# A change to a kernel

A Trainium2 kernel in raw Bass. Each change is traced through the code before it is run; then its result is given, and at the end why.

## The inputs

From the reference program:

~~~python
kernel_name = 'mk_metaformer_d2_conv_nchw128_r4_e8d652'
~~~

The reference program's inputs, by name, type and shape:

~~~text
x: float32 [8, 32, 64, 64]
L0_conv_w1_real: float32 [32, 32, 32, 32]
L0_conv_w1_imag: float32 [32, 32, 32, 32]
L0_conv_w2_real: float32 [32, 32, 32, 32]
L0_conv_w2_imag: float32 [32, 32, 32, 32]
L0_ffn_gate_w: float32 [16, 32]
L0_ffn_gate_b: float32 [16]
L0_ffn_weight1: float32 [16, 33, 128]
L0_ffn_weight2: float32 [16, 129, 32]
L1_conv_w_d: float32 [32, 32, 9]
L1_conv_b_d: float32 [32]
L1_conv_w_u: float32 [32, 32, 9]
L1_conv_b_u: float32 [32]
L1_conv_w_r: float32 [32, 32, 9]
L1_conv_b_r: float32 [32]
L1_conv_w_l: float32 [32, 32, 9]
L1_conv_b_l: float32 [32]
L1_ffn_gate_w: float32 [16, 32]
L1_ffn_gate_b: float32 [16]
L1_ffn_weight1: float32 [16, 33, 128]
L1_ffn_weight2: float32 [16, 129, 32]
~~~

## The kernel

This version passes the check below. Parts that the changes do not touch are left out, as marked.

~~~python
from contextlib import ExitStack
import numpy as np
import concourse.bass as bass
from concourse import mybir
B, C, H, W = 8, 32, 64, 64
P = 128
BL, BH = P // C, B * C // P
TOK = H * W
KY = W // 2
NE, NHID = 16, 128
Q = 4
HO = H // Q
TAPS = 9
NT = TOK // P
BANK = 512
NW = 4
WRUN = W // NW
MO = P // 2
CHAINS = ((0, 4), (4, 8))
OC = P // 2
SEEDS = ((0, 1), (1, 2))
KYC = 4
NCH = KY // KYC
X8 = H // 2 // Q
WCOLS = 2 * X8 * KYC * 2 * C
NF = BH * TOK
LN_C_EPS, LN_T_EPS = (1e-6, 1e-6), 1e-5
MASKED = -3.0e38
F32 = mybir.dt.float32
BF16 = mybir.dt.bfloat16
ALU = mybir.AluOpType
ACT = mybir.ActivationFunctionType
AX_X = mybir.AxisListType.X
def build_kernel(nc, x_in, dft, wspec, conv_w, conv_b, gate_w, gate_b, w1, w2, b2, own, out):
    with ExitStack() as ctx:
        def sb(name, shape, dt=F32):
            return ctx.enter_context(nc.sbuf_tensor(name, shape, dt))
        def sem(name):
            return ctx.enter_context(nc.semaphore(name))
        RA, RB, RCD = sb("RA", [P, NF]), sb("RB", [P, NF]), sb("RCD", [P, 2 * NF])
        RC, RD = RCD[:, 0:NF], RCD[:, NF:2 * NF]
        RE = sb("RE", [P, 3 * WCOLS])
        PS = ctx.enter_context(nc.psum_tensor("PS", [P, 8, BANK], F32))
# ... lines 44 to 47 left out
        convb_sb = sb("convb_sb", [P, 4])
        gate_sb = sb("gate_sb", [P, 2, BL * NE])
        proj = sb("proj", [P, 2, P + BL * NE])
        gateb_sb = sb("gateb_sb", [P, 2])
        w1_sb = sb("w1_sb", [C + 1, NE, NHID])
        w2_sb, b2_sb = sb("w2_sb", [P, 2, NE, C]), sb("b2_sb", [C, 2, NE])
        eps_sb = sb("eps_sb", [P, 2])
        sums, std, rstd = sb("sums", [P, 256]), sb("std", [P, 256]), sb("rstd", [P, 256])
        cand, top8 = sb("cand", [P, 4 * 8]), sb("top8", [P, 8])
        negmax, expsum, rsum = sb("negmax", [P, 1]), sb("expsum", [P, 1]), sb("rsum", [P, 1])
        ones = sb("ones", [1, C])
        rs_row, rs_rep = sb("rs_row", [1, P]), sb("rs_rep", [C, P])
        pooled = sb("pooled", [C + 1, B, NE])
        hid = sb("hid", [P, NE, B])
        eout = sb("eout", [C, B, NE])
        espread = sb("espread", [P, B, C])
        warm = sb("warm", [P, P], BF16)
        s_x = [sem(f"x_loaded{i}") for i in range(8)]
        s_dft, s_par = sem("dft_loaded"), sem("params_loaded")
        s_w1 = [sem(f"w1_loaded{i}") for i in range(2)]
        s_wc = [sem(f"wspec_loaded{i}") for i in range(3)]
        s_xr = sem("x_reloaded")
        s_set, s_zero = sem("memsets_done"), sem("xb_zeroed")
        s_gp, s_gpc = sem("gate_projected"), sem("gate_copied")
        s_cen, s_sq, s_sum = sem("ln_centred"), sem("squared"), sem("summed")
        s_xc, s_sqp = sem("centred_copied"), sem("squared_pool")
        s_std, s_rec, s_nrm = sem("std_ready"), sem("rstd_ready"), sem("ln_normed")
        s_full, s_da, s_dd = sem("group_full"), sem("group_drained_act"), sem("group_drained_dve")
        s_f2, s_xba, s_xbd = sem("spectrum_full"), sem("xb_written_act"), sem("xb_written_dve")
        s_mix, s_ma, s_md = sem("mixed"), sem("mix_drained_act"), sem("mix_drained_dve")
        s_t0, s_t1 = sem("products_re_turned"), sem("products_im_turned")
        s_tmp, s_comb = sem("products_im_copied"), sem("products_combined")
        s_tf, s_td = sem("turned_full"), sem("turned_drained")
        s_df, s_dr = sem("dft_h_full"), sem("dft_h_drained")
        s_if1, s_res = sem("image_full"), sem("residual_added")
        s_pr, s_lg = sem("projected"), sem("logits_scaled")
        s_ld, s_pm = sem("logits_drained"), sem("top8_of_quarter")
        s_mx, s_nm, s_rep = sem("top8_found"), sem("negmax_ready"), sem("top8_replaced")
        s_exp, s_rs, s_msk = sem("exps_ready"), sem("rsum_ready"), sem("weights_masked")
        s_ord = sem("weights_ordered")
        s_wt, s_wtd = sem("weights_turned"), sem("weights_scaled")
        s_rt, s_rr = sem("rsum_turned"), sem("rsum_row_copied")
        s_rb, s_rp = sem("rsum_spread"), sem("rsum_rep_copied")
        s_pl, s_pc = sem("pooled_full"), sem("pooled_copied")
        s_h, s_g = sem("hidden_full"), sem("gelu_done")
        s_o, s_ob = sem("experts_full"), sem("experts_biased")
        s_ot, s_os = sem("experts_turned"), sem("experts_spread")
        s_sc, s_ad = sem("scatter_full"), sem("scatter_added")
        s_ff, s_fd = sem("follower_full"), sem("follower_drained")
        s_st, s_cv = sem("state_ready"), sem("conv_ready")
        s_seed, s_arc, s_pad = sem("bias_in_bank"), sem("row_archived"), sem("state_zeroed")
        s_bits, s_arl = sem("banks_written"), sem("last_rows_archived")
        s_ph = [sem(f"columns_in{j}") for j in range(Q)]
        s_php = [sem(f"columns_in_pool{j}") for j in range(Q)]
        s_co = [sem(f"conv_out{i}") for i in range(NW)]
        s_cop = sem("conv_out_pool")
        s_x3, s_x3d, s_out = sem("conv_added_pool"), sem("conv_added_dve"), sem("stored")
        N_SET, N_PAR = 5, 7
        def blk(region, n):
            return region[:, n * P:(n + 1) * P]
        def banks(b0, nb):
            return PS[:, b0:b0 + nb, :].rearrange("p k c -> p (k c)")
        XB = RB[:, :].rearrange("p (s x z r q b) -> p s x z r q b", s=2, x=X8, z=2 * KYC, r=2, q=Q)
        Z = RCD[:, :].rearrange("p (c x w n) -> p c x w n", c=NCH, x=X8, w=2)
        V = RA[:, :].rearrange("p (c x a r n) -> p c x a r n", c=NCH, x=X8, a=2, r=2)
        V_of_b = RA[:, :].rearrange("p (c m b) -> p c m b", c=NCH, b=B)
        WR = RE[:, :].rearrange("p (s a x y n) -> p s a x y n", s=3, a=2, x=X8, y=KYC)
        imtmp = RE[:, 0:2 * 1024].rearrange("p (s n) -> p s n", s=2)
        square = RE[:, 2 * WCOLS:3 * WCOLS].rearrange("p (s n) -> p s n", s=2)
        LT = RD[:, 0:TOK].rearrange("p (t h n) -> p t h n", h=BH, t=NT)
        L = (RB[:, 0:TOK], RC[:, 0:TOK])
        L2, E = RD[:, 0:TOK], RD[:, TOK:2 * TOK]
        WTOK = RE[:, 0:WCOLS].rearrange("p (t n) -> p t n", t=NT)
        XW = RD.rearrange("p (i b o v) -> p i b o v", i=Q, b=B, o=HO)
        XV = RE[:, 0:NF].rearrange("p (j b o v) -> p j b o v", j=Q, b=B, o=HO)
        XF = RB[:, :].rearrange("p (v j b o) -> p (v j) b o", v=HO, j=Q, b=B)
        CO = RD.rearrange("p (k i w t o) -> p k i w t o", k=NW, i=Q, w=WRUN, t=BH)
        X3 = RA[:, :].rearrange("p (k t i w o) -> p k t i w o", k=NW, t=BH, i=Q, w=WRUN)
        state = RE[:, 2 * WCOLS + 3072:2 * WCOLS + 3072 + 4 * B * (HO + 2)].rearrange(
            "p (s b v) -> p s b v", s=4, b=B)
        def by_run(ap, k):
            return ap.rearrange("p (o i w) -> p i w o", o=HO, i=Q)[:, :, W - WRUN * (k + 1):W - WRUN * k, :]
        G_T1 = 0
        G_LT = (8, 12)
        LN0, EX0 = (0, 16), (8, 24)
        POOL_GROUPS = (1, 3, 5)
        LNS, EXS = (0, 13), (8, 21)
        def slot(j):
            return banks(2 * (j % 4), 2)
        def wait_drained(eng, j):
            eng.wait_ge(s_da, j // 2 + 1)
            if j >= 1:
                eng.wait_ge(s_dd, (j + 1) // 2)
        def wait_one_drained(eng, j):
            eng.wait_ge(s_dd if j % 2 else s_da, j // 2 + 1)
        def turn_slot(g):
            return banks(2 * (g % 2), 2)
        def dft_slot(g):
            return banks(4 + 2 * (g % 2), 2)
        def f1_pairs(g, i):
            o = RC.rearrange("p (t k r h) -> p t h r k", t=BH, k=KY, r=2)[:, g // 4, 16 * (g % 4):16 * (g % 4) + 16]
            return [(o, i.rearrange("p (h r k) -> p h r k", r=2, k=KY))]
        def t1_pairs(j):
            g = j - G_T1
            return [(RA[:, 1024 * g:1024 * g + 1024], slot(j))]
        def xb_pairs(c, first):
            pairs = []
            for bl in (first, first + 1):
                for q in range(Q):
                    i = PS[C * bl:C * bl + C, 2 * (c % 2):2 * (c % 2) + 2, :].rearrange(
                        "p h (z q r x) -> p q h z r x", q=Q, r=2, x=X8)
                    o = XB[C * q:C * q + C, c % 2, :, :, :, q].rearrange("p x z r (h b) -> p b h z r x", h=BH)
                    pairs.append((o[:, bl], i[:, q]))
            return pairs
        def z_bank(c, k):
            return RCD[:, 2048 * c + BANK * k:2048 * c + BANK * (k + 1)]
        def t2_pairs(c):
            pairs = []
            for bh in range(BH):
                o = RB[:, :].rearrange("p (t k b o) -> p t b k o", t=BH, k=KY, b=BL)[:, bh, :, KYC * c:KYC * c + KYC]
                i = turn_slot(c)[:, BANK * bh:BANK * (bh + 1)].rearrange("p (b y o) -> p b y o", b=BL, y=KYC)
                pairs.append((o, i))
            return pairs
        def if2_pairs(g):
            o = RD.rearrange("p (t h r k) -> p t k r h", t=BH, h=H, r=2)[:, g % 2, 8 * (g // 2):8 * (g // 2) + 8]
            return [(o, dft_slot(g).rearrange("p (k r h) -> p k r h", k=8, r=2))]
        def t3_pairs(g):
            return [(RB[:, 1024 * g:1024 * g + 1024], turn_slot(g))]
        def xw_pairs(g, i):
            i = i.rearrange("p (b o i v) -> p i b o v", b=BL, o=4, i=Q)
            return [(XW[:, k, :, 4 * (g % 4):4 * (g % 4) + 4, :].rearrange("p (b t) o v -> p t b o v", t=BH)[:, g // 4],
                     i[:, k]) for k in range(Q)]
        FED = (5, 9)
        def ln_slot(g):
            return banks(2 * (g % 4), 2)
        def lt_pair(l, j):
            g = j - G_LT[l]
            if l == 0:
                return L[0][:, 1024 * g:1024 * g + 1024], slot(j)
            return by_run(L[1], g), slot(j).rearrange("p (i w o) -> p i w o", i=Q, w=WRUN)
        def part(x, l, g):
            if l == 0:
                return x[:, 1024 * g:1024 * g + 1024]
            return x.rearrange("p (h w) -> p h w", w=W)[:, :, W - WRUN * (g + 1):W - WRUN * g]
        CW = (E, RC[:, TOK:2 * TOK])
        def centred(l, g):
            return RB[:, 1024 * (7 - g):1024 * (8 - g)] if l else RA[:, 1024 * g:1024 * g + 1024]
        def row_count(s, t):
            return 127 * (s // 2) + 63 * (s % 2) + t + 1
        def state_count(s, t, c):
            return len(CHAINS) * (row_count(s, t) - 1) + c + 1
        def seed_of(c):
            return next(i for i, (c0, c1) in enumerate(SEEDS) if c0 <= c < c1)
        def state_slot(s, u):
            return (u + 3 * (s % 2)) % 4
        def conv_bank(s, u, c):
            b0, b1 = CHAINS[c]
            c0, c1 = SEEDS[seed_of(c)]
            bank = 2 * c0 + (s + u + 1) % 2 * (c1 - c0) + c - c0
            return PS[:, bank, 0:(b1 - b0) * HO].rearrange("p (b v) -> p b v", v=HO)
        def archive_row(eng, s, q, u):
            eng.wait_ge(s_st, state_count(s, Q * q + u, len(CHAINS) - 1))
            return row_at(DST[s], s, q, u), state[:, state_slot(s, u), :, 1:1 + HO]
        def row_at(image, s, q, u):
            if s % 2:
                q, u = HO - 1 - q, Q - 1 - u
            if image is XF:
                return XF[:, Q * q + u]
            if image is XW:
                return XW[:, u, :, q, :]
            return XV[:, u, :, :, q]
        SRC, DST = (XW, XW, XV, XF), (XW, XW, XF, XF)
        MOVED = (5, 5, 4, 2)
        def on_pool(n, m):
            return m == 3 or (m == 2 and n % 2 == 0)
        def wait_columns(eng, j):
            share = sum(on_pool(j, i) for i in range(Q))
            eng.wait_ge(s_ph[j], 16 * (Q * len(MOVED) - share))
            eng.wait_ge(s_php[j], 16 * share)
        def move_rows(eng, n, mine, sems):
            o1 = HO - sum(MOVED[:n])
            o0 = o1 - MOVED[n]
            eng.wait_ge(s_arc, 63 + 63 - Q * o0)
            for j in range(Q):
                for i in range(Q):
                    if mine(j, i):
                        eng.dma_start(XV[C * i:C * i + C, j, :, o0:o1, :],
                                      XW[C * j:C * j + C, i, :, o0:o1, :]).then_inc(sems[j], 16)
        def move_columns(eng, v0, v1, mine, done):
            k = NW - 1 - v0 // (HO // NW)
            w0 = Q * v0 % WRUN
            eng.wait_ge(s_arl, 63 - Q * v0)
            for i in range(Q):
                for bl in range(BL):
                    if mine(i, bl):
                        eng.dma_start(CO[C * bl:C * bl + C, k, i, w0:w0 + Q * (v1 - v0)],
                                      XF[C * i:C * i + C, Q * v0:Q * v1, BH * bl:BH * bl + BH, :]
                                      ).then_inc(done, 16)
        def add_conv(eng, k, bh, done):
            eng.tensor_tensor(X3[:, k, bh], CO[:, k, :, :, bh], by_run(RC[:, TOK * bh:TOK * (bh + 1)], k),
                              ALU.add).then_inc(done, 1)
        block = ctx.enter_context(nc.Block())
        @block.sync
        def _(sp):
            for g in range(8):
                sp.dma_start(RA[:, 1024 * g:1024 * g + 1024], x_in[:, 1024 * g:1024 * g + 1024]).then_inc(s_x[g], 16)
            for c in range(2):
                sp.dma_start(RE[:, WCOLS * c:WCOLS * (c + 1)], wspec[c]).then_inc(s_wc[c], 16)
            for o, i in ((conv_sb, conv_w), (convb_sb, conv_b), (gate_sb, gate_w), (gateb_sb, gate_b),
                         (w2_sb, w2), (b2_sb, b2), (own_sb, own)):
                sp.dma_start(o[:], i).then_inc(s_par, 16)
            sp.dma_start(w1_sb[:], w1[0]).then_inc(s_w1[0], 16)
            for c in range(2, NCH):
                if c == 2:
                    sp.wait_ge(s_sum, 8)
                else:
                    sp.wait_ge(s_mix, 4 * (c - 2))
                sp.dma_start(RE[:, WCOLS * (c % 3):WCOLS * (c % 3 + 1)], wspec[c]).then_inc(s_wc[c % 3], 16)
            sp.wait_ge(s_t0, NCH)
            sp.wait_ge(s_t1, NCH)
            sp.dma_start(RC, x_in).then_inc(s_xr, 16)
            sp.wait_ge(s_h, 1)
            sp.dma_start(w1_sb[:], w1[1]).then_inc(s_w1[1], 16)
            for n in range(len(MOVED)):
                move_rows(sp, n, lambda j, i: n < len(MOVED) - 1 or not on_pool(j, i), s_ph)
            for k in range(3):
                move_columns(sp, 12 - 4 * k, 16 - 4 * k, lambda i, bl: True, s_co[k])
            move_columns(sp, 0, 4, lambda i, bl: not on_pool(i, bl), s_co[3])
            for i in range(2 * NW):
                halves = out.rearrange("p (k t a n) -> p k a t n", k=NW, t=BH, a=2)
                done = RA[:, :].rearrange("p (k t a n) -> p k a t n", k=NW, t=BH, a=2)
                sp.wait_ge(s_ad, 16 + 2 * (i + 1))
                sp.dma_start(halves[:, i // 2, i % 2], done[:, i // 2, i % 2]).then_inc(s_out, 16)
            sp.wait_ge(s_out, 16 * 2 * NW)
        @block.gpsimd
        def _(pool):
            pool.memset(RB[:, :], 0.0).then_inc(s_zero, 1)
            def squares(l):
                for g in POOL_GROUPS:
                    pool.wait_ge(s_xc, 8 * l + g + 1)
                    pool.wait_ge(s_sum, EX0[l] + g - 1)
                    xc = centred(l, g)
                    pool.tensor_tensor(square[:, 1, 0:1024], xc, xc, ALU.mult).then_inc(s_sqp, 1)
            squares(0)
            pool.memset(state, 0.0).then_inc(s_pad, 1)
            def archive(s, q, u):
                o, i = archive_row(pool, s, q, u)
                pool.tensor_copy(o, i).then_inc(s_arc, 1)
            for s in range(3):
                if s == 2:
                    move_rows(pool, len(MOVED) - 1, on_pool, s_php)
                    wait_columns(pool, 0)
                    pool.tensor_copy(XF[:, 0], XV[:, 0, :, :, 0])
                for r in range(1, H):
                    archive(s, r // Q, r % Q)
            for k in range(NW - 2):
                pool.wait_ge(s_co[k], 16 * Q * BL)
                for bh in range(BH):
                    add_conv(pool, k, bh, s_x3)
            move_columns(pool, 0, 4, on_pool, s_cop)
            squares(1)
        @block.tensor
        def _(pe):
            def group(j, ins, rhs):
                for n, lhs in enumerate(ins):
                    if rhs is None:
                        m = pe.transpose(blk(slot(j), n), lhs, ident)
                    else:
                        m = pe.matmul(blk(slot(j), n), lhs, rhs, start=True, stop=True)
                m.then_inc(s_full, 1)
            def centre_group(ln, g):
                if ln == 0:
                    pe.wait_ge(s_x[g], 16)
                else:
                    pe.wait_ge(s_ad, 2 * g + 2 if g < 2 else 16)
                if g >= 4:
                    pe.wait_ge(s_fd, 8 * ln + g - 3)
                for n in range(8):
                    if ln == 0:
                        src = blk(RA, 8 * g + n)
                    else:
                        first = 1024 * g + BANK * (n // Q)
                        src = RC[:, first + n % Q:first + BANK:Q]
                    m = pe.matmul(blk(ln_slot(g), n), src, centre, start=True, stop=True)
                m.then_inc(s_cen, 1)
            def norm_tokens(ln, follow):
                def follower(g):
                    pe.wait_ge(s_nrm, 8 * ln + g + 1)
                    follow(g).then_inc(s_ff, 1)
                if ln == 1:
                    follower(0)
                for g in range(2 * ln, 4):
                    centre_group(ln, g)
                for g in range(ln, 8):
                    follower(g)
                    if 1 <= g < 5:
                        centre_group(ln, g + 3)
            def keep_warm(bank, n):
                for _ in range(n):
                    pe.matmul(PS[:, bank, 0:P], warm[:, :], warm[:, :], start=True, stop=True)
# ... lines 348 to 350 left out
            def dft_w(g):
                for n in range(8):
                    m = pe.matmul(blk(ln_slot(g), n), blk(RD, 8 * g + n), fwd_w, start=True, stop=True)
                return m
# ... lines 355 to 357 left out
            for l in range(2):
                m = pe.matmul(PS[:, 6 + l, 0:BL * NE], centre, gate_sb[:, l, :], start=True, stop=True)
            m.then_inc(s_gp, 1)
            for g in range(8):
# ... lines 362 to 366 left out
            def spectrum(c):
# ... lines 368 to 371 left out
                if c >= 2:
                    pe.wait_ge(s_xbd, c - 1)
                    pe.wait_ge(s_xba, c - 1)
                for bh in range(BH):
                    for y in range(KYC):
                        m = pe.matmul(blk(PS[:, 2 * (c % 2) + bh, :], y), blk(RA, bh * KY + c * KYC + y), fwd_h,
                                      start=True, stop=True)
                m.then_inc(s_f2, 1)
            def mix(c):
# ... lines 381 to 383 left out
                for k in range(4):
                    if c >= 1:
                        pe.wait_ge(s_md if k < 2 else s_ma, 2 * (c - 1) + k % 2 + 1)
                    for n in range(8):
                        x, y = divmod(8 * k + n, KYC)
# ... lines 389 to 401 left out
            for c in range(NCH):
                if c == 0:
                    pe.wait_ge(s_xbd, NCH)
                    pe.wait_ge(s_xba, NCH)
                pe.wait_ge(s_md, 2 * NCH if c else 2)
                pe.wait_ge(s_ma, 2 * NCH if c else 2)
                for w, full, read in ((1, s_t1, s_tmp), (0, s_t0, s_comb)):
                    if c >= 2:
# ... lines 410 to 414 left out
            def turn(g, ins):
                for n, lhs in enumerate(ins):
                    m = pe.transpose(blk(turn_slot(g), n), lhs, ident)
                m.then_inc(s_tf, 1)
            def turn_spectrum(c):
                pe.wait_ge(s_comb, max(c + 1, NCH - 1))
                if c >= 2:
                    pe.wait_ge(s_td, c - 1)
                turn(c, [V_of_b[:, c, :, b] for b in range(B)])
            def dft_h(g):
                pe.wait_ge(s_td, 2 * (g // 2) + 2)
                if g >= 2:
                    pe.wait_ge(s_dr, g - 1)
                for n in range(8):
                    m = pe.matmul(blk(dft_slot(g), n), blk(RB, KY * (g % 2) + 8 * (g // 2) + n), inv_h,
                                  start=True, stop=True)
                m.then_inc(s_df, 1)
# ... lines 432 to 440 left out
            def turn_image(g):
                if g == 0:
                    pe.wait_ge(s_dr, 7)
                if g == 4:
                    pe.wait_ge(s_dr, 8)
                pe.wait_ge(s_td, 8 + max(g - 1, 0))
                turn(g, [blk(RD, 8 * g + n) for n in range(8)])
            def dft_w_back(g):
                pe.wait_ge(s_td, 8 + g + 1)
                if g < 2:
                    pe.wait_ge(s_dr, 7 + g)
                else:
                    pe.wait_ge(s_res, g - 1)
                for n in range(8):
                    m = pe.matmul(blk(dft_slot(g), n), blk(RB, 8 * g + n), inv_w, start=True, stop=True)
                m.then_inc(s_if1, 1)
            turn_image(0)
            turn_image(1)
            for g in range(8):
                dft_w_back(g)
                if g + 2 < 8:
                    turn_image(g + 2)
            def experts(l):
                if l == 0:
                    pe.wait_ge(s_gpc, 2)
                    pe.wait_ge(s_res, 6)
                    keep_warm(0, 16)
                    pe.wait_ge(s_res, 8)
                if l == 1:
                    pe.wait_ge(s_st, state_count(3, H - 1, len(CHAINS) - 1))
                for g in range(8):
                    if l == 1:
                        if g < 4:
                            pe.wait_ge(s_x3, 2 * (g // 2) + 2)
                        else:
                            pe.wait_ge(s_x3d, g - 3)
                    if g >= 2:
                        pe.wait_ge(s_xc, 8 * l + g - 1)
                    for n in range(8):
                        t, bh = 8 * (g // 2) + n, g % 2
                        src = blk(RC, bh * NT + t) if l == 0 else blk(RA, 8 * g + n)
                        m = pe.matmul(PS[:, 4 * (g % 2) + n // 2, 192 * (n % 2):192 * (n % 2) + 192], src,
                                      proj[:, l, :], start=True, stop=True)
                    m.then_inc(s_pr, 1)
                for g in range(4):
                    pe.wait_ge(s_lg, 8 * l + 2 * g + 2)
                    if g % 2 == 0:
                        pe.wait_ge(s_xc, 8 * l + 7 + g // 2)
                    group(G_LT[l] + g, [LT[:, 8 * g + n].rearrange("p h n -> p (h n)") for n in range(8)], None)
                pe.wait_ge(s_ld, 4 * l + 4)
                keep_warm(0, 110)
                pe.wait_ge(s_rs, l + 1)
                pe.transpose(PS[0:1, 6, 0:P], rsum[:, :], ident).then_inc(s_rt, 1)
                def pool_tokens(g):
                    pe.wait_ge(s_wtd, 4 * l + g + 1)
                    for t in range(8 * g, 8 * g + 8):
                        for bh in range(BH):
                            xc = blk(centred(l, 2 * (t // 8) + bh), t % 8)
                            for a in range(2):
                                own_rows = slice(MO * a, MO * (a + 1))
                                own_cols = slice(MO * bh + 2 * NE * a, MO * bh + 2 * NE * (a + 1))
                                m = pe.matmul(PS[own_rows, 4 + bh, own_cols], xc[:, own_rows], WTOK[:, t, own_cols],
                                              start=(t == 0), stop=(t == NT - 1))
                    return m
                for g in range(4):
                    pe.wait_ge(s_ord if l else s_msk, g + 1)
                    if g >= 2:
                        pe.wait_ge(s_wtd, 4 * l + g - 1)
                    for n in range(8):
                        m = pe.transpose(blk(banks(2 * (g % 2), 2), n), blk(CW[l], 8 * g + n), ident)
                    m.then_inc(s_wt, 1)
                    if g < 2:
                        keep_warm(7, 14)
                    if g == 1 + 2 * l:
                        pe.wait_ge(s_rr, l + 1)
                        pe.matmul(PS[0:C, 7, 0:P], ones[:, :], rs_row[:, :], start=True, stop=True).then_inc(s_rb, 1)
                    if g >= 1:
                        pool_tokens(g - 1)
# ... lines 519 to 521 left out
                pe.wait_ge(s_w1[l], 16)
                for e in range(NE):
                    for a in range(2):
                        units = slice(MO * a, MO * (a + 1))
# ... lines 526 to 529 left out
                pe.wait_ge(s_g, l + 1)
                for e in range(NE):
                    m = pe.matmul(PS[0:C, 7, B * e:B * e + B], w2_sb[:, l, e, :], hid[:, e, :], start=True, stop=True)
                m.then_inc(s_o, 1)
# ... lines 534 to 539 left out
                for k in range(16):
                    if k >= 4:
                        pe.wait_ge(s_ad, 16 * l + k - 3)
                    if l == 0:
                        bh, ch = divmod(k, 8)
                    else:
                        ch, bh = divmod(k, 2)
                    rhs = CW[l][:, ch * BANK:(ch + 1) * BANK]
                    pe.matmul(PS[:, 4 + k % 4, :], espread[:, BL * bh:BL * bh + BL, :].rearrange("p b o -> p (b o)"), rhs,
                              start=True, stop=True).then_inc(s_sc, 1)
                    if l == 0 and k in FED:
                        centre_group(1, FED.index(k))
            experts(0)
            def turn_rows(g):
                for n in range(8):
                    bl, hb = divmod(n, 2)
                    m = pe.transpose(blk(ln_slot(g), n), blk(RA, 8 * g + BL * hb + bl), ident)
                return m
            norm_tokens(1, turn_rows)
# ... lines 559 to 564 left out
                def step(q, u):
                    for c, (b0, b1) in enumerate(CHAINS):
                        pe.wait_ge(s_st, state_count(s, Q * q + u - 1, c))
                        if c == SEEDS[seed_of(c)][0]:
                            pe.wait_ge(s_seed, len(SEEDS) * (63 * s + Q * q + u - 1) + seed_of(c) + 1)
                        for d in range(3):
                            prev = state[:, state_slot(s, u - 1), b0:b1, d:d + HO]
                            for o in range(0, P, OC):
                                m = pe.matmul(conv_bank(s, u, c)[o:o + OC], conv_sb[:, s, d, o:o + OC], prev,
                                              start=False, stop=(d == 2), skip_group_check=True)
                        m.then_inc(s_cv, 1)
# ... lines 576 to 579 left out
        def _(act):
            act.dma_start(dft_sb[:], dft).then_inc(s_dft, 16)
            def root(n, first, width, eps):
                act.wait_ge(s_sum, n + 1)
                act.activation(std[:, first:first + width], sums[:, first:first + width], ACT.Sqrt, bias=eps,
                               scale=1.0 / C).then_inc(s_std, 1)
            def norm_tokens(ln, pairs):
                def drain_follower(g):
                    act.wait_ge(s_ff, 8 * ln + g + 1)
                    for o, i in pairs(g, ln_slot(g)):
                        m = act.copy(o, i)
                    m.then_inc(s_fd, 1)
                for g in range(8):
# ... lines 593 to 597 left out
                    if LN0[ln] + g >= 2:
                        act.wait_ge(s_sum, LN0[ln] + g - 1)
                    act.activation(square[:, g % 2, 0:1024], ln_slot(g), ACT.Square).then_inc(s_sq, 1)
                    if ln == 1 and g < 2:
                        root(LN0[1] + g, 32 * g, 32, eps_sb[:, 0:1])
# ... lines 603 to 607 left out
            def drain(j, pairs):
                act.wait_ge(s_full, j + 1)
                for o, i in pairs(j):
                    m = act.copy(o, i)
                m.then_inc(s_da, 1)
# ... lines 613 to 616 left out
            def spread(c):
                act.wait_ge(s_f2, c + 1)
                if c == 0:
                    act.wait_ge(s_zero, 1)
                if c >= 2:
                    act.wait_ge(s_mix, 4 * (c - 1))
                for o, i in xb_pairs(c, 2):
                    m = act.copy(o, i)
                m.then_inc(s_xba, 1)
# ... lines 626 to 643 left out
            def experts(l):
                for g in range(8):
                    act.wait_ge(s_pr, 8 * l + g + 1)
                    xc = PS[:, 4 * (g % 2):4 * (g % 2) + 4, 0:384].rearrange("p k (j n) -> p k j n", j=2)[:, :, :, 0:P]
                    t0, bh = 8 * (g // 2), g % 2
                    raw = PS[:, 4 * (g % 2):4 * (g % 2) + 4, 0:384].rearrange("p k (j n) -> p k j n", j=2)[:, :, :, P:]
                    act.copy(LT[:, t0:t0 + 8, bh, :].rearrange("p (k j) n -> p k j n", j=2), raw)
                    if g not in POOL_GROUPS:
                        act.wait_ge(s_sum, EX0[l] + g - 1)
                        act.activation(square[:, g % 2, 0:1024].rearrange("p (k j n) -> p k j n", k=4, j=2), xc,
                                       ACT.Square).then_inc(s_sq, 1)
                    act.copy(centred(l, g).rearrange("p (k j n) -> p k j n", k=4, j=2), xc).then_inc(s_xc, 1)
                    if g >= 1:
                        root(EX0[l] + g - 1, 32 * (g - 1), 32, eps_sb[:, 1:2])
                root(EX0[l] + 7, 224, 32, eps_sb[:, 1:2])
                for j in range(G_LT[l], G_LT[l] + 4):
                    act.wait_ge(s_full, j + 1)
# ... lines 661 to 664 left out
                if l == 1:
                    for k in range(NW):
                        act.wait_ge(s_msk, 4 + k + 1)
                        act.copy(CW[1][:, 1024 * k:1024 * k + 1024].rearrange("p (i w o) -> p i w o", i=Q, w=WRUN),
                                 by_run(E, k)).then_inc(s_ord, 1)
                        if k == 0:
                            act.wait_ge(s_rt, l + 1)
                            act.copy(rs_row[:, :], PS[0:1, 6, 0:P]).then_inc(s_rr, 1)
                else:
                    act.wait_ge(s_rt, l + 1)
                    act.copy(rs_row[:, :], PS[0:1, 6, 0:P]).then_inc(s_rr, 1)
# ... lines 676 to 682 left out
            def seed(s, u, i):
                c0, c1 = SEEDS[i]
                n = (CHAINS[c0][1] - CHAINS[c0][0]) * HO
                first = 2 * c0 + (s + u + 1) % 2 * (c1 - c0)
                banks_of = PS[:, first:first + c1 - c0, 0:n]
                act.copy(banks_of, convb_sb[:, s:s + 1].unsqueeze(2).to_broadcast([P, c1 - c0, n])).then_inc(s_seed, 1)
            act.wait_ge(s_bits, 1)
            for u in (1, 2):
                for i in range(len(SEEDS)):
                    seed(0, u, i)
            for s in range(4):
                def step(q, u, after):
                    if after < 4:
                        for i, (c0, c1) in enumerate(SEEDS):
                            act.wait_ge(s_st, state_count(s, Q * q + u, c1 - 1))
                            seed(after, u if after == s else u - 1, i)
                    if s == 3:
                        o, i = archive_row(act, s, q, u)
                        act.copy(o, i).then_inc(s_arl, 1)
                for r in range(1, H):
                    step(r // Q, r % Q, s if r < H - 2 else s + 1)
            experts(1)
        @block.vector
        def _(dve):
# ... lines 707 to 711 left out
            def norm_tokens(ln):
                def total(g):
                    dve.wait_ge(s_sq, LNS[ln] + g + 1)
                    dve.tensor_reduce(sums[:, 32 * g:32 * g + 32],
                                      square[:, g % 2, 0:1024].rearrange("p (a c) -> p a c", c=C), AX_X,
                                      ALU.add).then_inc(s_sum, 1)
                def norm(g):
                    r = rstd[:, 32 * g:32 * g + 32]
                    dve.wait_ge(s_std, LN0[ln] + g + 1)
                    dve.reciprocal(r, std[:, 32 * g:32 * g + 32]).then_inc(s_rec, 1)
                    dve.wait_ge(s_rec, LN0[ln] + g + 1)
                    if ln == 0:
                        m = dve.tensor_tensor(RD[:, 1024 * g:1024 * g + 1024].rearrange("p (a c) -> p a c", c=C),
                                              ln_slot(g).rearrange("p (a c) -> p a c", c=C),
                                              r.unsqueeze(2).to_broadcast([P, 32, C]), ALU.mult)
                    else:
                        for hb in range(2):
                            k = slice(BANK * hb, BANK * (hb + 1))
                            m = dve.tensor_tensor(
                                RA[:, 1024 * g:1024 * g + 1024][:, k].rearrange("p (b j c) -> p j b c", b=BL, j=Q),
                                ln_slot(g)[:, k].rearrange("p (j b c) -> p j b c", b=BL, j=Q),
                                r[:, 16 * hb:16 * hb + 16].rearrange("p (j b) -> p j b", b=BL).unsqueeze(3)
                                .to_broadcast([P, Q, BL, C]), ALU.mult)
                    m.then_inc(s_nrm, 1)
                def add_experts(first, last):
                    for k in range(first, last):
                        x2 = RC[:, BANK * k:BANK * (k + 1)]
                        dve.wait_ge(s_sc, k + 1)
                        dve.tensor_tensor(x2, PS[:, 4 + k % 4, :], x2, ALU.add).then_inc(s_ad, 1)
                if ln == 0:
# ... lines 742 to 747 left out
                    norm(2)
                else:
                    add_experts(0, FED[0] + 1)
                    total(0)
# ... lines 752 to 763 left out
            def drain(j, pairs):
                dve.wait_ge(s_full, j + 1)
                for o, i in pairs(j):
                    m = dve.tensor_copy(o, i)
                m.then_inc(s_dd, 1)
            norm_tokens(0)
            dve.wait_ge(s_gp, 1)
            dve.tensor_copy(proj[:, :, P:], PS[:, 6:8, 0:BL * NE]).then_inc(s_gpc, 1)
            for j in range(G_T1 + 1, G_T1 + 8, 2):
                drain(j, t1_pairs)
            def spread(c):
                dve.wait_ge(s_f2, c + 1)
                if c == 0:
                    dve.wait_ge(s_zero, 1)
                if c >= 2:
                    dve.wait_ge(s_mix, 4 * (c - 1))
                for o, i in xb_pairs(c, 0):
                    m = dve.tensor_copy(o, i)
                m.then_inc(s_xbd, 1)
            spread(0)
            for c in range(NCH):
                if c + 1 < NCH:
                    spread(c + 1)
                for k in (0, 1):
                    dve.wait_ge(s_mix, 4 * c + k + 1)
                    dve.tensor_copy(z_bank(c, k), PS[:, 4 + k, :]).then_inc(s_md, 1)
            dve.tensor_copy(proj[:, :, 0:P], centre.unsqueeze(1).to_broadcast([P, 2, P])).then_inc(s_gpc, 1)
            for c in range(NCH):
                dve.wait_ge(s_t0, c + 1)
                dve.wait_ge(s_tmp, c + 1)
                by_re = banks(4 * (c % 2), 2).rearrange("p (x a r n) -> p x a r n", x=X8, a=2, r=2)
                by_im = imtmp[:, c % 2, :].rearrange("p (x a r n) -> p x a r n", x=X8, a=2, r=2)
                dve.tensor_tensor(V[:, c, :, :, 0, :], by_re[:, :, :, 0, :], by_im[:, :, :, 1, :], ALU.subtract)
                dve.tensor_tensor(V[:, c, :, :, 1, :], by_re[:, :, :, 1, :], by_im[:, :, :, 0, :],
                                  ALU.add).then_inc(s_comb, 1)
            for g in range(8):
                dve.wait_ge(s_df, g + 1)
                for o, i in if2_pairs(g):
                    m = dve.tensor_copy(o, i)
                m.then_inc(s_dr, 1)
            dve.wait_ge(s_xr, 16)
            for g in range(8):
                dve.wait_ge(s_if1, g + 1)
                x1 = RC[:, 1024 * g:1024 * g + 1024]
                dve.tensor_tensor(x1, dft_slot(g), x1, ALU.add).then_inc(s_res, 1)
            def experts(l):
                def total(g):
                    if g in POOL_GROUPS:
                        dve.wait_ge(s_sqp, 3 * l + g // 2 + 1)
                    else:
                        dve.wait_ge(s_sq, EXS[l] + (g + 1) // 2 + 1)
                    dve.tensor_reduce(sums[:, 32 * g:32 * g + 32],
                                      square[:, g % 2, 0:1024].rearrange("p (a c) -> p a c", c=C), AX_X,
                                      ALU.add).then_inc(s_sum, 1)
                def scale(g):
                    t0, bh = 8 * (g // 2), g % 2
                    r = rstd[:, :].rearrange("p (t h b) -> p h t b", h=BH, b=BL)[:, bh, t0:t0 + 8, :]
                    dve.wait_ge(s_std, EX0[l] + g + 1)
                    dve.reciprocal(r, std[:, 32 * g:32 * g + 32].rearrange("p (t b) -> p t b", b=BL)
                                   ).then_inc(s_rec, 1)
                    dve.wait_ge(s_rec, EX0[l] + g + 1)
                    lt = LT[:, t0:t0 + 8, bh, :].rearrange("p t (b e) -> p t b e", e=NE)
                    dve.tensor_tensor(lt, lt, r.unsqueeze(3).to_broadcast([P, 8, BL, NE]), ALU.mult).then_inc(s_lg, 1)
                if l == 1:
                    dve.wait_ge(s_co[NW - 2], 16 * Q * BL)
                    add_conv(dve, NW - 2, 0, s_x3d)
                    add_conv(dve, NW - 2, 1, s_x3d)
                total(0)
                for g in range(8):
                    if g < 7:
                        total(g + 1)
                    scale(g)
                    if l == 1 and g == 2:
                        share = sum(on_pool(i, bl) for i in range(Q) for bl in range(BL))
                        dve.wait_ge(s_cop, 16 * share)
                        dve.wait_ge(s_co[NW - 1], 16 * (Q * BL - share))
                        add_conv(dve, NW - 1, 0, s_x3d)
                        add_conv(dve, NW - 1, 1, s_x3d)
                for g in range(4):
                    dve.wait_ge(s_ld, 4 * l + g + 1)
                    dve.max(cand[:, 8 * g:8 * g + 8], part(L[l], l, g)).then_inc(s_pm, 1)
                dve.wait_ge(s_pm, 4 * l + 4)
                dve.max(top8[:, :], cand[:, :]).then_inc(s_mx, 1)
                dve.wait_ge(s_mx, l + 1)
                dve.tensor_scalar(negmax[:, :], top8[:, 0:1], -1.0, None, ALU.mult).then_inc(s_nm, 1)
                dve.match_replace(L2, top8[:, :], L[l], MASKED).then_inc(s_rep, 1)
                dve.wait_ge(s_exp, l + 1)
                dve.reciprocal(rsum[:, :], expsum[:, :]).then_inc(s_rs, 1)
                dve.wait_ge(s_rep, l + 1)
                def mask(g):
                    left, chosen = (part(x, l, g) for x in (L2, E))
                    dve.scalar_tensor_tensor(out=chosen, in0=left, scalar=MASKED / 2, in1=chosen,
                                             op0=ALU.is_le, op1=ALU.mult).then_inc(s_msk, 1)
                def weigh(g):
                    dve.wait_ge(s_wt, 4 * l + g + 1)
                    dve.tensor_tensor(WTOK[:, 8 * g:8 * g + 8, :].rearrange("p t (b e) -> p (t b) e", e=NE),
                                      banks(2 * (g % 2), 2).rearrange("p (a e) -> p a e", e=NE),
                                      rstd[:, 64 * g:64 * g + 64].unsqueeze(2).to_broadcast([P, 64, NE]),
                                      ALU.mult).then_inc(s_wtd, 1)
                mask(0)
                mask(1)
# ... lines 865 to 877 left out
                for b in range(B):
                    bh, bl = divmod(b, BL)
                    m = dve.tensor_tensor(pooled[0:C, b, :], PS[C * bl:C * bl + C, 4 + bh, NE * b:NE * b + NE],
                                          rs_rep[:, NE * b:NE * b + NE], ALU.mult)
                m.then_inc(s_pc, 1)
                dve.wait_ge(s_o, l + 1)
                dve.tensor_tensor(eout[:, :, :].rearrange("p b e -> p e b"),
                                  PS[0:C, 7, 0:P].rearrange("p (e b) -> p e b", b=B),
                                  b2_sb[:, l, :].unsqueeze(2).to_broadcast([C, NE, B]), ALU.add).then_inc(s_ob, 1)
                dve.wait_ge(s_ot, l + 1)
                dve.scalar_tensor_tensor(out=espread[:, :, :],
                                         in0=PS[:, 4, 0:C].unsqueeze(1).to_broadcast([P, B, C]),
                                         scalar=rsum[:, :], in1=own_sb[:, :].unsqueeze(2).to_broadcast([P, B, C]),
                                         op0=ALU.mult, op1=ALU.mult).then_inc(s_os, 1)
                if l == 1:
                    for k in range(16):
                        dve.wait_ge(s_sc, 16 + k + 1)
                        run, half, bh = k // 4, k // 2 % 2, k % 2
                        x4 = RA[:, 2048 * run + 1024 * bh + BANK * half:2048 * run + 1024 * bh + BANK * (half + 1)]
                        dve.tensor_tensor(x4, PS[:, 4 + k % 4, :], x4, ALU.add).then_inc(s_ad, 1)
            experts(0)
            norm_tokens(1)
            for s in range(4):
                if s % 2 == 0:
                    if s == 0:
                        dve.wait_ge(s_pad, 1)
                        dve.wait_ge(s_fd, 16)
                    else:
                        wait_columns(dve, 0)
                    for b0, b1 in CHAINS:
                        dve.tensor_copy(state[:, 0, b0:b1, 1:1 + HO], row_at(SRC[s], s, 0, 0)[:, b0:b1, :]).then_inc(s_st, 1)
                else:
                    dve.wait_ge(s_arc, 63 * (s - 1) + 62)
                def step(q, u):
                    for c, (b0, b1) in enumerate(CHAINS):
                        r = Q * q + u
                        dve.wait_ge(s_cv, len(CHAINS) * (63 * s + r - 1) + c + 1)
                        if c == 0 and s == 3 and r > Q:
                            dve.wait_ge(s_arl, r - Q)
                        elif c == 0 and 63 * s + r > Q:
                            dve.wait_ge(s_arc, 63 * s + r - Q)
                        dve.scalar_tensor_tensor(out=state[:, state_slot(s, u), b0:b1, 1:1 + HO], in0=conv_bank(s, u, c),
                                                 scalar=0.0, in1=row_at(SRC[s], s, q, u)[:, b0:b1, :],
                                                 op0=ALU.max, op1=ALU.add).then_inc(s_st, 1)
# ... lines 922 to 926 left out
def dft_tables():
    f = np.float64
    centre = np.eye(P, dtype=f) - np.kron(np.eye(BL), np.full((C, C), 1.0 / C))
    w, ky = np.arange(W), np.arange(KY)
    a = 2 * np.pi * np.outer(w, ky) / W
# ... lines 932 to 945 left out
def banded(w):
    m = np.zeros((Q, C, 3, Q, C), w.dtype)
    for d in range(3):
        for i in range(Q):
            for j in range(Q):
                k = Q * (d - 1) + i - j + TAPS // 2
                if 0 <= k < TAPS:
                    m[i, :, d, j, :] = w[:, :, k].T
    return m.reshape(P, 3, P)
def kernel(**inputs):
    import concourse.bacc as bacc
    from concourse.bass_utils import run_bass_kernel_spmd
    a = {k: np.asarray(v) for k, v in inputs.items()}
    x = a["x"].reshape(BH, BL, C, TOK).transpose(1, 2, 0, 3).reshape(P, NF)
    ws = np.stack([np.stack([a[f"L0_conv_w{n}_{p}"] for p in ("real", "imag")]) for n in (1, 2)])
    ws = ws.reshape(2, 2, C, C, Q, X8, NCH, KYC).transpose(6, 4, 2, 0, 5, 7, 1, 3).reshape(NCH, P, WCOLS)
    conv_w = np.stack([banded(a[f"L1_conv_w_{s}"]) for s in "durl"], 1)
    conv_b = np.stack([np.tile(a[f"L1_conv_b_{s}"], Q) for s in "durl"], 1)
    gate = np.zeros((BL, C, 2, BL, NE), np.float32)
    for l in range(2):
        for b in range(BL):
            gate[b, :, l, b, :] = a[f"L{l}_ffn_gate_w"].T
    gate_b = np.stack([np.tile(a[f"L{l}_ffn_gate_b"], B) for l in range(2)], 1)
    w1 = np.stack([a[f"L{l}_ffn_weight1"].transpose(1, 0, 2) for l in range(2)])
    w2 = np.stack([a[f"L{l}_ffn_weight2"][:, :NHID].transpose(1, 0, 2) for l in range(2)], 1)
    b2 = np.stack([a[f"L{l}_ffn_weight2"][:, NHID].T for l in range(2)], 1)
    own = np.repeat(np.eye(B, dtype=np.float32), NE, 0)
    arrays = {"x_in": x, "dft": dft_tables(), "wspec": ws, "conv_w": conv_w, "conv_b": conv_b,
              "gate_w": gate.reshape(P, 2, BL * NE), "gate_b": gate_b, "w1": w1, "w2": w2, "b2": b2, "own": own}
    arrays = {k: np.ascontiguousarray(v) for k, v in arrays.items()}
    nc = bacc.Bacc("TRN2", target_bir_lowering=False, num_devices=1)
    args = [nc.dram_tensor(k, v.shape, F32, kind="ExternalInput").ap() for k, v in arrays.items()]
    args.append(nc.dram_tensor("out", (P, NF), F32, kind="ExternalOutput").ap())
    build_kernel(nc, *args)
    r = run_bass_kernel_spmd(nc, [arrays], core_ids=[0])
    y = np.asarray(r.results[0]["out"])
    y = y.reshape(BL, C, NW, BH, Q, WRUN, HO)[:, :, ::-1].transpose(3, 0, 1, 6, 4, 2, 5)
    return np.ascontiguousarray(y.reshape(B, C, H, W))
~~~

## The check

Each version is built for the chip and then run in the instruction-level simulator with its race detector on. The run must end, and the outputs must be finite and agree with the reference within bounds. A version can fail by a data race, a semaphore race, a deadlock, NaN or inf, wrong values, a read of memory that it has not written, or a refusal by the build. The simulator fills memory that was never written with NaN and refuses most reads of bytes that still belong to an earlier tile. The race detector takes semaphore waits and drains, with what follows from them, as order. Queue order serves between TensorE's matmuls and transposes, except in the row-tile case below; on another engine it does not order a compute instruction's write after an earlier compute instruction's read, whatever the distance. It also counts as data races, when nothing orders them, two engines on one PSUM bank and 32-partition quadrant, reads included; two matmuls from different row tiles of one tiling mode into one bank and quadrant; and two Pool instructions in which different Q7 cores both read or both write the same 16 partitions, the cores being counted from each operand's start partition. A wait on an engine's compute instruction covers its earlier compute instructions. Most reads of SBUF or PSUM bytes last written under another tensor's name are refused, padding included.

## Change 1, to the kernel above

~~~diff
--- before.py
+++ after.py
@@ -80,7 +80,7 @@
         s_tf, s_td = sem("turned_full"), sem("turned_drained")
         s_df, s_dr = sem("dft_h_full"), sem("dft_h_drained")
         s_if1, s_res = sem("image_full"), sem("residual_added")
-        s_pr, s_lg = sem("projected"), sem("logits_scaled")
+        s_pr, s_lg, s_lgd = sem("projected"), sem("logits_scaled_pool"), sem("logits_scaled_dve")
         s_ld, s_pm = sem("logits_drained"), sem("top8_of_quarter")
         s_mx, s_nm, s_rep = sem("top8_found"), sem("negmax_ready"), sem("top8_replaced")
         s_exp, s_rs, s_msk = sem("exps_ready"), sem("rsum_ready"), sem("weights_masked")
@@ -190,6 +190,10 @@
                 return x[:, 1024 * g:1024 * g + 1024]
             return x.rearrange("p (h w) -> p h w", w=W)[:, :, W - WRUN * (g + 1):W - WRUN * g]
         CW = (E, RC[:, TOK:2 * TOK])
+        def logits(g):
+            return LT[:, 8 * (g // 2):8 * (g // 2) + 8, g % 2, :].rearrange("p t (b e) -> p t b e", e=NE)
+        def rstd_of(g):
+            return rstd[:, :].rearrange("p (t h b) -> p h t b", h=BH, b=BL)[:, g % 2, 8 * (g // 2):8 * (g // 2) + 8, :]
         def centred(l, g):
             return RB[:, 1024 * (7 - g):1024 * (8 - g)] if l else RA[:, 1024 * g:1024 * g + 1024]
         def row_count(s, t):
@@ -282,13 +286,19 @@
         @block.gpsimd
         def _(pool):
             pool.memset(RB[:, :], 0.0).then_inc(s_zero, 1)
-            def squares(l):
-                for g in POOL_GROUPS:
-                    pool.wait_ge(s_xc, 8 * l + g + 1)
-                    pool.wait_ge(s_sum, EX0[l] + g - 1)
-                    xc = centred(l, g)
-                    pool.tensor_tensor(square[:, 1, 0:1024], xc, xc, ALU.mult).then_inc(s_sqp, 1)
-            squares(0)
+            def gate_groups(l):
+                for g in range(7):
+                    if g in POOL_GROUPS:
+                        pool.wait_ge(s_xc, 8 * l + g + 1)
+                        pool.wait_ge(s_sum, EX0[l] + g - 1)
+                        xc = centred(l, g)
+                        pool.tensor_tensor(square[:, 1, 0:1024], xc, xc, ALU.mult).then_inc(s_sqp, 1)
+                    if g >= 1:
+                        pool.wait_ge(s_rec, EX0[l] + g)
+                        pool.tensor_tensor(logits(g - 1), logits(g - 1),
+                                           rstd_of(g - 1).unsqueeze(3).to_broadcast([P, 8, BL, NE]),
+                                           ALU.mult).then_inc(s_lg, 1)
+            gate_groups(0)
             pool.memset(state, 0.0).then_inc(s_pad, 1)
             def archive(s, q, u):
                 o, i = archive_row(pool, s, q, u)
@@ -305,7 +315,7 @@
                 for bh in range(BH):
                     add_conv(pool, k, bh, s_x3)
             move_columns(pool, 0, 4, on_pool, s_cop)
-            squares(1)
+            gate_groups(1)
         @block.tensor
         def _(pe):
             def group(j, ins, rhs):
@@ -483,7 +493,10 @@
                                       proj[:, l, :], start=True, stop=True)
                     m.then_inc(s_pr, 1)
                 for g in range(4):
-                    pe.wait_ge(s_lg, 8 * l + 2 * g + 2)
+                    if g < 3:
+                        pe.wait_ge(s_lg, 6 * l + 2 * g + 2)
+                    else:
+                        pe.wait_ge(s_lgd, 2 * l + 2)
                     if g % 2 == 0:
                         pe.wait_ge(s_xc, 8 * l + 7 + g // 2)
                     group(G_LT[l] + g, [LT[:, 8 * g + n].rearrange("p h n -> p (h n)") for n in range(8)], None)
@@ -816,14 +829,13 @@
                                       square[:, g % 2, 0:1024].rearrange("p (a c) -> p a c", c=C), AX_X,
                                       ALU.add).then_inc(s_sum, 1)
                 def scale(g):
-                    t0, bh = 8 * (g // 2), g % 2
-                    r = rstd[:, :].rearrange("p (t h b) -> p h t b", h=BH, b=BL)[:, bh, t0:t0 + 8, :]
                     dve.wait_ge(s_std, EX0[l] + g + 1)
-                    dve.reciprocal(r, std[:, 32 * g:32 * g + 32].rearrange("p (t b) -> p t b", b=BL)
+                    dve.reciprocal(rstd_of(g), std[:, 32 * g:32 * g + 32].rearrange("p (t b) -> p t b", b=BL)
                                    ).then_inc(s_rec, 1)
-                    dve.wait_ge(s_rec, EX0[l] + g + 1)
-                    lt = LT[:, t0:t0 + 8, bh, :].rearrange("p t (b e) -> p t b e", e=NE)
-                    dve.tensor_tensor(lt, lt, r.unsqueeze(3).to_broadcast([P, 8, BL, NE]), ALU.mult).then_inc(s_lg, 1)
+                    if g >= 6:
+                        dve.wait_ge(s_rec, EX0[l] + g + 1)
+                        dve.tensor_tensor(logits(g), logits(g), rstd_of(g).unsqueeze(3).to_broadcast([P, 8, BL, NE]),
+                                          ALU.mult).then_inc(s_lgd, 1)
                 if l == 1:
                     dve.wait_ge(s_co[NW - 2], 16 * Q * BL)
                     add_conv(dve, NW - 2, 0, s_x3d)
~~~

### Trace

1. The hunks, in order.
 - Semaphores: `s_lg` becomes Pool's count; `s_lgd` is added.
 - Helpers `logits(g)` (slice of `LT`, in `RD`) and `rstd_of(g)` (slice of `rstd`).
 - Pool: `squares(l)` becomes `gate_groups(l)`, adding six in-place multiplies on `LT`, each after a wait on `s_rec`.
 - Pool: the second call is replaced too.
 - PE: the wait before the logit transposes splits into `s_lg` at 6l+2g+2 for g<3 and `s_lgd` at 2l+2 for g=3.
 - DVE: `scale(g)` keeps every reciprocal, but its `s_rec` wait and multiply only for g=6,7.

2. Helpers. The old DVE code used `LT[:, t0:t0+8, bh, :]` split into (b e), with t0=8*(g//2), bh=g%2; `logits(g)` is the same. The old `r` indexed h=bh, t0:t0+8; `rstd_of(g)` is the same. The multiply has shape [128, 8, 4, 16], three free dims. Both inputs are fp32 in SBUF and start at partition 0. The Trainium skill's PSUM page bars GpSimd from PSUM; `RCD` and `rstd` are both `sb` tensors. The operands are legal, and no buffer grows.

3. Is each logit block written before Pool reads it? ACT at group g does `act.copy(LT...raw)`, perhaps a square, then the `centred` copy with `s_xc`. Pool's `s_xc` waits come only at g=1,3,5, with values 8l+2, 8l+4, 8l+6.
 - Trip g=1 handles logits(0), covered by 8l+2.
 - Trip g=2 handles logits(1), covered by the same 8l+2.
 - Trip g=3 handles logits(2) after 8l+4; g=4 logits(3).
 - Trip g=5 handles logits(4) after 8l+6; g=6 logits(5), the sixth block, also inside 8l+6.
 Every ACT write precedes under the rule that a wait on an engine's compute instruction covers its earlier compute instructions. Independently, `s_rec` follows `s_std`, whose root for g is issued in ACT's trip g+1.

4. Is `rstd_of(g-1)` ready? Pool waits `s_rec >= EX0[l]+g`. Reciprocal g-1 brings the count to EX0[l]+(g-1)+1, the same number. The counts are contiguous: norm 0 gives 1..8, experts 0 gives 9..16, norm 1 gives 17..24, experts 1 gives 25..32. For l=0, Pool waits 9..14; for l=1, 25..30. DVE alone increments it, in order.

5. Does the new in-order Pool stream close a cycle with DVE's totals? DVE runs total(0), then total(g+1), scale(g).
 - Pool g=1: square(1) is issued first, then 9 is awaited. Scale(0) follows total(1), which needs `s_sqp` 1, already issued.
 - Pool g=2: 10 needs scale(1) after total(2), which takes ACT's square.
 - Pool g=3: square(3) waits `s_sum` 10, that is total(0) and total(1). It issues, total(3) can run, then scale(2) gives 11.
 - Pool g=4: 12 needs scale(3) after total(4), an ACT square, and root(3) in ACT trip 4, which waits `s_sum` 12, total(3). All come from work already issued.
 - Pool g=5: square(5) waits `s_sum` 12, then 13 comes from scale(4) after total(5).
 - Pool g=6: 14 comes from scale(5) after total(6), an ACT square.
 PE's projections wait only on `s_xc` and the conv semaphores, so none waits on Pool's multiplies. The chain advances.

6. For l=1, DVE stops at g==2 for `s_cop` and `s_co[NW-1]`. Pool queues `move_columns(pool, 0, 4, on_pool, s_cop)` before `gate_groups(1)`, and `s_co[3]` is fed from SP. Pool's g=4 wait for 28 waits behind the two `add_conv` calls, but they need nothing from `gate_groups`. No cycle.

7. PE counts. Transposes at g read blocks 2g and 2g+1. For l=0: g=0 waits 2, g=1 waits 4, g=2 waits 6, the last Pool block. For l=1: 8, 10, 12, with six increments already there. For g=3, `s_lgd` reaches 2, then 4, from DVE g=6 and 7. DVE's own multiply still waits `s_rec` EX0+7 and EX0+8 after its reciprocal, which guards the same-engine read-after-write that the Trainium skill's Vector page warns of. Each semaphore has one incrementing engine and rising thresholds.

8. Did dropping DVE's `s_rec` wait for g<6 expose a later DVE read of `rstd`? `weigh` reads all 256 columns after the g=7 wait at EX0+8, which covers the earlier reciprocals. Closed there.

9. Can something overwrite what Pool still reads? `L2` (the `LT` bytes) is written by `match_replace` after `s_ld` 4l+4. That comes after ACT's drains, which wait on `s_full` from transposes that waited on `s_lg` 6l+6. The same path precedes the `rstd` writes in `norm_tokens(1)`. The body of those drains (lines 661 to 664) is left out, but the `s_full` wait is printed.

10. Did PE's old wait on DVE's scaling protect other bytes? For l=1, ACT drains into `L[1]` in `RC`, which `add_conv` reads. ACT first passes `root(EX0[1]+7, ...)`, which waits `s_sum` 32, total(7), issued by DVE after both late `add_conv` calls; Pool's `add_conv` calls are covered by `s_x3`. In PSUM, transposes at g=0 use banks 0 and 1 after `s_xc` 8l+7, and g=2 uses banks 4 and 5 after 8l+8. Those waits stay.

11. Concurrency inside the interleaved buffers: while Pool scales logits(0) (h=0), ACT may write h=1 of the same t. These are different 64-element runs. `rstd_of(0)` and `rstd_of(1)` are different groups of four columns. Two Pool multiplies touch different blocks, and all operands start at partition 0, so each core keeps its own 16 partitions.

12. Pool's neighbours: `memset(state)` now follows logits(5). Its `s_pad` is awaited only after DVE's `experts(0)`, so the delay costs time alone. `state` begins at 2*4096+3072, past `square` slot 1, which ends there.

13. Weighing: the counts match and no cycle was found. The riskiest new access is Pool's in-place write of `LT` between ACT's copy and PE's transposes. It is closed by `pool.wait_ge(s_rec, EX0[l] + g)` in front and `pe.wait_ge(s_lg, 6 * l + 2 * g + 2)` behind. Left-out lines of `experts` are a small residual doubt. The forecast is a pass.

Verdict before the run: it passes the check (chance of passing: 92 in 100).

### Result

The version passed the check. It also gave the right result on a Trainium2 chip.

## Why change 1 passed

A near version deadlocked:

~~~text
DeadlockException: Deadlock detected!
simulate(): machine quiescent with 65 timeline(s) still parked — deadlock:
  core 0 I-2169: parked on SemWait { wait: SyncWait { sync_type: semaphore, id: 123, ant_name: Some("centred_copied"), wait_mode: sem_ge_imm, wait_value: Some(4), wait_reg: None }, receive_overhead_ns: 29 }
  core 0 I-232: parked on SemWait { wait: SyncWait { sync_type: semaphore, id: 126, ant_name: Some("rstd_ready"), wait_mode: sem_ge_imm, wait_value: Some(9), wait_reg: None }, receive_overhead_ns: 35 }
[cut]
~~~

From that version to this one:

~~~diff
--- before.py
+++ after.py
@@ -289,4 +289,9 @@
             def gate_groups(l):
                 for g in range(7):
+                    if g in POOL_GROUPS:
+                        pool.wait_ge(s_xc, 8 * l + g + 1)
+                        pool.wait_ge(s_sum, EX0[l] + g - 1)
+                        xc = centred(l, g)
+                        pool.tensor_tensor(square[:, 1, 0:1024], xc, xc, ALU.mult).then_inc(s_sqp, 1)
                     if g >= 1:
                         pool.wait_ge(s_rec, EX0[l] + g)
@@ -294,10 +299,4 @@
                                            rstd_of(g - 1).unsqueeze(3).to_broadcast([P, 8, BL, NE]),
                                            ALU.mult).then_inc(s_lg, 1)
-                    if g not in POOL_GROUPS:
-                        continue
-                    pool.wait_ge(s_xc, 8 * l + g + 1)
-                    pool.wait_ge(s_sum, EX0[l] + g - 1)
-                    xc = centred(l, g)
-                    pool.tensor_tensor(square[:, 1, 0:1024], xc, xc, ALU.mult).then_inc(s_sqp, 1)
             gate_groups(0)
             pool.memset(state, 0.0).then_inc(s_pad, 1)
@@ -838,4 +837,8 @@
                         dve.tensor_tensor(logits(g), logits(g), rstd_of(g).unsqueeze(3).to_broadcast([P, 8, BL, NE]),
                                           ALU.mult).then_inc(s_lgd, 1)
+                if l == 1:
+                    dve.wait_ge(s_co[NW - 2], 16 * Q * BL)
+                    add_conv(dve, NW - 2, 0, s_x3d)
+                    add_conv(dve, NW - 2, 1, s_x3d)
                 total(0)
                 for g in range(8):
~~~

The change puts Pool into a loop with DVE. `scale(0)` on DVE follows `total(1)`, which waits for `s_sqp` 1, and only Pool's square of group 1 gives that. Pool's multiply for logits(0) waits for `s_rec` 9, which `scale(0)` gives. It holds because `pool.tensor_tensor(square[:, 1, 0:1024], xc, xc, ALU.mult).then_inc(s_sqp, 1)` now stands before `pool.wait_ge(s_rec, EX0[l] + g)` in the same trip.

The near version had those two in the other order. It also lacked DVE's two `add_conv` calls before `total(0)` at l=1, which the stall at l=0 never reached. At g=1 Pool waited for 9 with the square queued behind it, so DVE stood in `total(1)` and no reciprocal came. I-232, parked on "rstd_ready" 9, is likely that Pool wait: by the printed counts no other wait asks for 9. I-2169, parked on "centred_copied" 4, is likely PE at g=5. After its third copy, ACT stands in `root(EX0[l] + g - 1, ...)` at g=2, which needs `s_sum` 10 from `total(1)`, so `s_xc` stays at 3.

The rule comes from the code: a queue stopped at a wait issues nothing behind it, so what feeds that wait must be issued first.

The trace in hindsight. The forecast was right. Step 5 decided it: it took Pool and DVE trip by trip and saw each square issued before the reciprocal that depends on it. Step 5 is false in the clause "PE's projections wait only on `s_xc` and the conv semaphores". Before group 0 they also wait for `s_gpc` 2 and `s_res` 6 and 8 at l=0, and for `s_st` at l=1. None of these waits needs a Pool multiply of its own layer, so they close no cycle; but `s_st` at l=1 does follow layer 0's multiplies, through `s_pad`, so "none waits on Pool's multiplies" is too wide. Step 11 is false, without harm, in "ACT may write h=1 of the same t": Pool has waited for `s_xc` 8l+2 before it scales logits(0), so ACT's copy of group 1 is already done. Step 12 is false in saying that `square` slot 1 ends where `state` begins: each slot is 2048 wide, and `state` lies in the second half of slot 1, past the 1024 columns that the squares use, so there is still no overlap. Step 9 rested partly on the left-out drain lines of `experts`, and said so. The pass settles that doubt for the simulator, and the right result on the chip agrees.

To carry over. When work moves to an engine that also produces an input further up the same chain, check in each loop trip that its producing instruction is issued before its wait on the chain's later result.
